# A change to a kernel

A Trainium2 kernel in raw Bass. Each change is traced through the code before it is run; then its result is given, and at the end why.

## The inputs

From the reference program:

~~~python
kernel_name = 'mk_cond_seq_d4_seqx_r8_7ae296'
~~~

The reference program's inputs, by name, type and shape:

~~~text
x: float32 [32, 128, 144]
cond_1152: float32 [32, 144]
L0_cond_g1: float32 [1]
L0_cond_g2: float32 [1]
L0_cond_qkv_w: float32 [432, 144]
L0_cond_qkv_b: float32 [432]
L0_cond_qg: float32 [1]
L0_cond_kg: float32 [1]
L0_cond_proj_w: float32 [144, 144]
L0_cond_proj_b: float32 [144]
L0_cond_fc1_w: float32 [576, 144]
L0_cond_fc1_b: float32 [576]
L0_cond_fc2_w: float32 [144, 576]
L0_cond_fc2_b: float32 [144]
L0_cond_ada_w: float32 [864, 144]
L0_cond_ada_b: float32 [864]
L1_cond_w_qkv: float32 [144, 432]
L1_cond_b_qkv: float32 [432]
L1_cond_w_proj: float32 [144, 144]
L1_cond_b_proj: float32 [144]
L1_cond_w_fc1: float32 [144, 576]
L1_cond_b_fc1: float32 [576]
L1_cond_w_fc2: float32 [576, 144]
L1_cond_b_fc2: float32 [144]
L1_cond_w_ada: float32 [144, 864]
L1_cond_b_ada: float32 [864]
L2_cond_qkv_w: float32 [144, 432]
L2_cond_qkv_b: float32 [432]
L2_cond_out_w: float32 [144, 144]
L2_cond_out_b: float32 [144]
L2_cond_w1: float32 [144, 576]
L2_cond_b1: float32 [576]
L2_cond_w2: float32 [576, 144]
L2_cond_b2: float32 [144]
L2_cond_ada_w: float32 [144, 864]
L2_cond_ada_b: float32 [864]
L3_cond_qkv_w: float32 [144, 432]
L3_cond_qkv_b: float32 [432]
L3_cond_proj_w: float32 [144, 144]
L3_cond_proj_b: float32 [144]
L3_cond_fc1_w: float32 [144, 576]
L3_cond_fc1_b: float32 [576]
L3_cond_fc2_w: float32 [576, 144]
L3_cond_fc2_b: float32 [144]
L3_cond_ada_w: float32 [144, 864]
L3_cond_ada_b: float32 [864]
~~~

## The kernel

This version passes the check below. Parts that the changes do not touch are left out, as marked.

~~~python
from contextlib import ExitStack
import concourse.bass as bass
from concourse import mybir
F32 = mybir.dt.float32
BF16 = mybir.dt.bfloat16
ALU = mybir.AluOpType
ACT = mybir.ActivationFunctionType
AX_X = mybir.AxisListType.X
LAYERS = 4
KINDS = "aaat"
SEQS, TOK, DIM = 32, 128, 144
HEADS = 16
# ... lines 13 to 18 left out
GB = 4
GT = GB * TOK
GROUPS = SEQS // GB
QKM = 96
QKT = 2 * DIM // QKM
FCT = 5
# ... lines 25 to 31 left out
CHUNKS = HEADS // CH
STEPS = GB * CHUNKS
AHEAD = 3 * CHUNKS
# ... lines 35 to 53 stand in the diff
    flips = ["T1_0", "T1_1"] if nxt else []
    qk = ["QK0", "QK1", "QK2"] if nxt == "a" else []
    tok = ["Q0", "Q1", "Q2", "Q3"] if nxt == "t" else []
    vals = ["V0", "V1"] if nxt == "a" else []
    maxT = ["mT0", "mT1"] if nxt == "a" else []
    if this is None:
        return flips + qk + tok + vals + maxT
    if this == "a":
        start = ["mT2", "mT3"] + flips + qk[:1] + ["OD0"] + qk[1:] + ["OD1"]
# ... lines 63 to 69 stand in the diff
    bank = LIN_BANK[use]
    same = [name for name in order[:order.index(use)] if LIN_BANK[name] == bank]
    if same:
        return same[-1], 0
    if this is None:
        return None, 0
# ... lines 76 to 84 stand in the diff
    "t1_done": 2, "t2_done": 2,
    "h1_ready_act": 4, "h1_ready_dve": 4, "h2_ready_act": 4, "h2_ready_dve": 4,
    "qk_done": QKT, "qk_taken": QKT, "qk_high": QKT, "qk_mid": QKT, "qk_low": QKT,
    "v_done": 2, "v_ready": 2,
    "score_done": STEPS, "max_done": STEPS, "max_high": GB, "max_low": GB,
    "mT_done": GB, "mT_copied": GB,
    "st_done": STEPS, "exp_done": STEPS, "pv_done": STEPS,
    "o_copied": GB, "o_tok_done": GB, "o_recip": GB, "o_normed": GB, "o_flip_done": GB, "oT_ready": GB,
    "proj_done": 2, "proj_gated": 2, "x_attn": 2,
    "fc1_done": 2 * FCT, "gelu_ready": 2 * FCT, "fc2_done": 2, "mlp_gated": 2, "x_mlp": 2,
    "mods1": 2, "mods2": 2,
    "tok_done": GB, "tok_ready": GB, "tok_prod": GB, "tok_scores": GB, "tok_max": GB, "tok_less": GB,
# ... lines 97 to 99 left out
}
PER_GROUP_DMA = {"parts_stored": 3, "stack_loaded": 6, "m_loaded0": 2, "m_loaded1": 2, "m_loaded2": 2,
                 "m_loaded3": 2, "gates_loaded": 2,
# ... lines 103 to 108 stand in the diff
        self.seqs = range(h * n, (h + 1) * n)
        self.here = slice(h * n, (h + 1) * n)
        self.tokens = slice(h * n * TOK, (h + 1) * n * TOK)
# ... lines 112 to 117 left out
class Group:
    def __init__(self, base, reg=None):
        self.base, self.reg = base, reg
    def plus(self, n):
        return Group(self.base + n, self.reg)
    def times(self, n, more=0):
        whole = self.base * n + more
        return whole if self.reg is None else self.reg * n + whole
    @property
    def is_first(self):
        return self.reg is None and self.base == 0
    def in_layer(self, n):
        if self.reg is None:
            return (self.base % GROUPS) * n
        return self.reg * n + (self.base % GROUPS) * n
def blocks_kernel(nc, t, out):
    ctx = ExitStack()
    with ctx:
        def sb(name, shape, dt=F32):
            return ctx.enter_context(nc.sbuf_tensor(name, shape, dt))
# ... lines 138 to 140 left out
        w_h = [sb(f"w_h{l}", [128, W_COLS]) for l in range(LAYERS)]
        w_h_rem = [sb(f"w_h_rem{l}", [128, W_COLS], BF16) for l in range(LAYERS)]
        w_o = [sb(f"w_o{l}", [128, DIM]) for l in range(LAYERS)]
        w_o_rem = [sb(f"w_o_rem{l}", [REM + 1, DIM]) for l in range(LAYERS)]
        w_f2 = [sb(f"w_f2{l}", [128, FCT, DIM]) for l in range(LAYERS)]
        mod_main = sb("mod_main", [128, LAYERS, 4, SEQS])
        mod_rem = sb("mod_rem", [REM_ROWS, LAYERS, 4, SEQS])
# ... lines 148 to 159 left out
        hT = [sb(f"hT{i}", [128, GT]) for i in range(2)]
# ... lines 161 to 186 left out
        gelu = sb("gelu", [128, FCT, GT])
# ... lines 188 to 195 left out
        mod_last = norm2[0:REM, :].rearrange("p (l i b) -> p l i b", l=LAYERS, i=4)
# ... lines 197 to 204 left out
        tok_less = p_room[:, n0:2 * n0].rearrange("p (i n) -> p i n", i=2)
        tok_o = p_room[:, 2 * n0:2 * n0 + 4 * DIM].rearrange("p (i n) -> p i n", i=4)
# ... lines 207 to 212 stand in the diff
        c_exp_rem = sb("c_exp_rem", [REM, 2, SEQS])
        silu = sb("silu", [128, SEQS])
        silu_rem = sb("silu_rem", [REM + 1, SEQS])
        w_ada = [q_room[:, l * 6 * DIM:(l + 1) * 6 * DIM] for l in range(LAYERS)]
        flat = gelu[:, :, :].rearrange("p t n -> p (t n)")
        gate_rows = flat[0:SEQS, 0:LAYERS * 2 * DIM].rearrange("b (l n) -> b l n", l=LAYERS)
        w_ada_rem = [raw_room[0:REM + 1, l * 6 * DIM:(l + 1) * 6 * DIM] for l in range(LAYERS - 1)]
        w_ada_rem.append(flat[0:REM + 1, LAYERS * 2 * DIM:(LAYERS * 2 + 6) * DIM])
        w_stage = [k_room[:, l * W_COLS:(l + 1) * W_COLS] for l in range(LAYERS)]
# ... lines 222 to 233 left out
        gates_dram = nc.dram_tensor("gates_dram", [LAYERS, 2, SEQS, DIM], F32, kind="Internal").ap()
        mix_dram = nc.dram_tensor("mix_dram", [GB, HEADS, TOK, HD], F32, kind="Internal").ap()
        S = {name: ctx.enter_context(nc.semaphore(name)) for name in [*PER_GROUP, *PER_GROUP_DMA]}
        setup = {name: ctx.enter_context(nc.semaphore("set_" + name)) for name in (
            "x", "weights_first", "weights", "stage_clear", "staged", "split", "c", "ada0", "ada1", "ada2", "ada3", "gain", "const", "ones",
            "clear", "c_exp", "silu", "mods_done", "mods_kept", "gates_kept", "gates_stored", "picks", "carrier", "out")}
        block = ctx.enter_context(nc.Block())
        def need(eng, name, group, k, ago=0):
            unit = 1 if name in PER_GROUP else 16
            if name in TOKEN_ONLY:
                group = group.plus(-FIRST_TOKEN_GROUP)
            n = PER_GROUP[name] if name in PER_GROUP else PER_GROUP_DMA[name]
            value = group.times(unit * n, unit * (n * (1 - ago) + k + 1))
            if group.reg is None and value <= 0:
                return
            eng.wait_ge(S[name], value)
        def start_with(eng, names):
            for name in names:
                eng.sem_inc(S[name], PER_GROUP[name] if name in PER_GROUP else 16 * PER_GROUP_DMA[name])
        def layers(eng, body):
            for l in range(LAYERS):
# ... lines 255 to 260 stand in the diff
            return ("v_done", 1) if kinds[0] == "a" else ("tok_done", GB - 1)
        @block.sync
        def _(eng):
# ... lines 264 to 266 left out
            for l in range(LAYERS):
# ... lines 268 to 274 left out
            eng.wait_ge(setup["gates_kept"], LAYERS)
# ... lines 276 to 283 left out
            def load_stack(J):
                for i, (part, ready) in enumerate(((part_high, "qk_high"), (part_mid, "qk_mid"),
# ... lines 286 to 316 left out
            def load_max(J, b):
                need(eng, "mT_copied", J, b)
# ... lines 319 to 321 left out
            first = Group(0)
            load_gates(first, 0)
            load_stack(first)
            load_max(first, 0)
            load_max(first, 1)
            def body(G, l, nxt):
                if KINDS[l] == "a":
                    load_max(G, 2)
                    load_max(G, 3)
                else:
                    for b in range(GB):
                        mix(G, b)
                if nxt is not None and KINDS[nxt] == "a":
                    load_stack(G.plus(1))
                    load_max(G.plus(1), 0)
                    load_max(G.plus(1), 1)
                need(eng, "x_mlp", G, 1)
                eng.sem_inc(setup["carrier"], 1)
                if l == LAYERS - 1:
                    at = G.in_layer(GB)
                    eng.dma_start(out[bass.ds(at, GB)].rearrange("b t d -> t b d"), x[:, bass.ds(at, GB), :])\
                       .then_inc(setup["out"], 16)
                if nxt is not None:
                    load_gates(G.plus(1), nxt)
            layers(eng, body)
            eng.wait_ge(setup["out"], 16 * GROUPS)
        @block.gpsimd
        def _(eng):
# ... lines 350 to 374 left out
            def mods_of(J, l, i):
                need(eng, ("h1_ready_act", "h2_ready_act")[i], J, 3, ago=1)
                need(eng, ("h1_ready_dve", "h2_ready_dve")[i], J, 3, ago=1)
# ... lines 378 to 383 left out
            def rstd_of(J, i, h=0):
                piece = Piece(i, h)
                need(eng, ("n1_var", "n2_var")[i], J, piece.var + 2)
                need(eng, ("n1_ready", "n2_ready")[i], J, piece.normed, ago=1)
                eng.tensor_tensor(rstd[i][:, piece.here], var[i][:, piece.here], neg_half[:, piece.here], ALU.pow)\
                   .then_inc(S[("n1_rstd", "n2_rstd")[i]], 1)
# ... lines 390 to 407 left out
            eng.wait_ge(setup["mods_kept"], 2 * LAYERS + 1)
            eng.wait_ge(setup["const"], CONSTS)
# ... lines 410 to 424 stand in the diff
                mods_of(G, l, 1)
                if nxt and KINDS[nxt] == "a":
                    lows(G.plus(1))
                rstd_of(G, 1, 0)
# ... lines 429 to 438 stand in the diff
                eng.dma_start(x[:, h * n:(h + 1) * n, :], t["x"][h * n:(h + 1) * n].rearrange("b t d -> t b d"))\
                   .then_inc(setup["x"], 16)
            eng.dma_start(part_of[:, :], t["part_of"]).then_inc(setup["staged"], 16)
            eng.wait_ge(setup["stage_clear"], 1)
            for l in range(LAYERS):
# ... lines 444 to 449 left out
                eng.dma_start(w_h[l][:, :], t[f"h_w{l}"][0:128, :]).then_inc(done, 16)
# ... lines 451 to 456 left out
            eng.activation(c_exp[:, 0, :], cT[:, :], ACT.Exp, scale=-1.0).then_inc(setup["c_exp"], 1)
            eng.activation(c_exp_rem[:, 0, :], cT_rem[0:REM, :], ACT.Exp, scale=-1.0)\
               .then_inc(setup["c_exp"], 1)
            for l in range(LAYERS):
# ... lines 461 to 466 stand in the diff
                name, k = h_read_by(i, kinds)
                need(eng, name, J, k, ago=1)
                need(eng, ("h1_parts", "h2_parts")[i], J, (3, 7)[i], ago=1)
                bank = lin[LIN_BANK[("T1_0", "T2_0")[i]]]
                for b in range(2):
                    eng.activation(hT_last[i][:, b * TOK:(b + 1) * TOK], bank[0:REM_ROWS, b * 256 + TOK:(b + 1) * 256],
                                   ACT.Identity, bias=mods_rem[i][:, 0, b:b + 1],
                                   scale=mods_rem[i][:, 1, b:b + 1])\
                       .then_inc(S[("h1_ready_act", "h2_ready_act")[i]], 1)
                for b in range(2):
                    eng.activation(hT[i][:, b * TOK:(b + 1) * TOK], bank[:, b * 256:b * 256 + TOK], ACT.Identity,
                                   bias=mods[i][:, 0, b:b + 1], scale=mods[i][:, 1, b:b + 1])\
                       .then_inc(S[("h1_ready_act", "h2_ready_act")[i]], 1)
# ... lines 480 to 482 left out
            def head_norms(J):
# ... lines 484 to 486 left out
                eng.activation(norm_y[:, 0, :], norm_t[:, 0, :], ACT.Exp, scale=-0.5)\
                   .then_inc(S["norm_exp"], 1)
            def high(J, l, T):
# ... lines 490 to 497 left out
                eng.activation(part_high[:, T, :], src, ACT.Copy).then_inc(S["qk_high"], 1)
            def values(J, h):
# ... lines 500 to 503 left out
                eng.activation(v_aug[:, 2 * h:2 * h + 2, :, 0:HD],
                               bank[:, 0:2 * DIM].rearrange("p (b h d) -> p b h d", b=2, d=HD), ACT.Copy)\
                   .then_inc(S["v_ready"], 1)
            def copy_max(J, b):
                need(eng, "mT_done", J, b)
                need(eng, f"m_loaded{b}", J, 1, ago=1)
                eng.activation(max_T[:, b, :], lin_b[LIN_BANK[f"mT{b}"]][0:2 * HEADS, 0:TOK], ACT.Copy)\
                   .then_inc(S["mT_copied"], 1)
# ... lines 512 to 518 left out
            def copy_oT(G, b):
                need(eng, "o_flip_done", G, b)
                if b == 0:
                    need(eng, "proj_done", G, 1, ago=1)
                bank = lin[LIN_BANK[f"OD{b}"]]
                eng.activation(oT_rem[0:REM, b * TOK:(b + 1) * TOK], bank[0:REM, TOK:2 * TOK], ACT.Copy)
                eng.activation(oT[:, b * TOK:(b + 1) * TOK], bank[:, 0:TOK], ACT.Copy).then_inc(S["oT_ready"], 1)
            def token_qkv(J, b):
                need(eng, "tok_done", J, b)
                need(eng, "tok_weighted", J, b, ago=1)
                eng.activation(tok_qkv[:, b, :], lin[LIN_BANK[f"Q{b}"]][:, 0:3 * DIM], ACT.Copy)\
                   .then_inc(S["tok_ready"], 1)
            def token_exp(J, b):
                need(eng, "tok_less", J, b)
                eng.activation(tok_e[:, b % 2, :], tok_less[:, b % 2, :], ACT.Exp, scale=float(HD) ** -0.5)\
                   .then_inc(S["tok_exp"], 1)
            eng.wait_ge(setup["gates_stored"], 16)
            eng.wait_ge(setup["ones"], ONES)
            eng.wait_ge(setup["const"], CONSTS)
            first = Group(0)
            modulated(first, 0)
            for T in range(QKT):
                squares(first, T)
            head_norms(first)
            for T in range(QKT):
                high(first, 0, T)
            values(first, 0)
# ... lines 546 to 552 stand in the diff
                    if i >= PBUFS:
                        need(eng, "pv_done", G, i - PBUFS)
                    else:
                        need(eng, "pv_done", G, i - PBUFS + STEPS, ago=1)
                    eng.activation(probs[:, i % PBUFS, :], st_bank[i % 2][:, :], ACT.Exp, scale=float(HD) ** -0.5)\
                       .then_inc(S["exp_done"], 1)
                    if i == 5:
                        copy_max(G, 3)
                    if i == 7 and nxt is not None:
                        modulated(G.plus(1), 0, kinds)
                    if i in (9, 11, 13) and kinds[1] == "a":
                        if nxt == 0:
                            squares(G.plus(1), (i - 9) // 2)
                        else:
                            high(G.plus(1), nxt, (i - 9) // 2)
                    if i >= 6 and i % 4 == 2:
# ... lines 569 to 579 stand in the diff
                    token_exp(G, 2)
                    token_exp(G, 3)
                    copy_oT(G, 0)
                    copy_oT(G, 1)
                    if nxt is not None:
                        modulated(G.plus(1), 0, kinds)
# ... lines 586 to 593 stand in the diff
                        for T in range(QKT):
                            high(G.plus(1), 0, T)
                elif kinds[1] == "t":
                    for b in range(GB):
                        token_qkv(G.plus(1), b)
                for h in range(2):
                    half = slice(h * GT // 2, (h + 1) * GT // 2)
                    need(eng, "fc2_done", G, h, ago=1)
                    for T in range(FCT):
# ... lines 603 to 610 stand in the diff
                elif kinds[1] == "t":
                    token_exp(G.plus(1), 0)
                    token_exp(G.plus(1), 1)
            layers(eng, body)
        @block.vector
        def _(eng):
            start_with(eng, ("h1_parts", "h2_parts", "n1_stats", "n1_aggr", "n1_var", "n1_ready", "n2_stats", "n2_aggr", "n2_var",
                             "n2_ready", "h1_ready_dve", "h2_ready_dve", "qk_taken", "qk_mid", "max_done",
                             "max_high", "max_low", "o_recip", "o_normed", "proj_gated", "x_attn",
                             "mlp_gated", "x_mlp", "tok_prod", "tok_scores", "tok_max", "tok_less", "tok_sum",
                             "tok_recip", "tok_values", "tok_normed", "qk_rest", "norm_max", "norm_y2", "norm_t", "norm_y", "qk_scaled"))
            eng.memset(k_room[:, :], 0.0).then_inc(setup["stage_clear"], 1)
# ... lines 623 to 628 stand in the diff
            eng.tensor_scalar(c_exp_rem[:, 1, :], c_exp_rem[:, 0, :], 1.0, None, ALU.add).then_inc(setup["silu"], 1)
            eng.memset(silu_rem[:, :], 1.0).then_inc(setup["silu"], 1)
# ... lines 631 to 646 left out
            for l in range(LAYERS):
# ... lines 648 to 659 left out
            eng.wait_ge(setup["staged"], 16 * (1 + 3 * LAYERS))
            for l in range(LAYERS):
# ... lines 662 to 679 left out
            eng.wait_ge(setup["mods_done"], LAYERS + 1)
            eng.tensor_copy(mod_rem[:, :, :, :].rearrange("p l i b -> p (l i b)"), lin[0][0:REM_ROWS, :])\
               .then_inc(setup["mods_kept"], 1)
            eng.wait_ge(setup["split"], 7 * LAYERS)
            eng.memset(k_room[:, :].bitcast(BF16), -1.0).then_inc(setup["ones"], 1)
            eng.wait_ge(setup["mods_kept"], 2 * LAYERS + 1)
            def stand_alone(eng):
                eng.sem_inc(setup["carrier"], 1)
# ... lines 688 to 694 stand in the diff
                stand_alone(eng)
                for b in piece.seqs:
# ... lines 697 to 716 left out
            def normalise(J, l, i, h=0):
                pre, piece = ("n1", "n2")[i], Piece(i, h)
                need(eng, pre + "_rstd", J, piece.rstd)
                need(eng, ("t1_done", "t2_done")[i], J, 1 if i == 0 else h, ago=1)
                for b in piece.seqs:
                    src = x[:, bass.ds(J.in_layer(GB) + b, 1), :].rearrange("p o d -> p (o d)")
                    if l == 0:
                        ins = eng.tensor_scalar(normed[i][:, b, :], src, rstd[i][:, b:b + 1], None, ALU.mult)
                    else:
                        ins = eng.tensor_scalar(normed[i][:, b, :], src, moments[i][:, b, 0:1], rstd[i][:, b:b + 1],
                                                ALU.subtract, ALU.mult)
                    ins.then_inc(S[pre + "_ready"], 1)
                need(eng, pre + "_ready", J, piece.normed)
                n = len(piece.seqs)
                eng.tensor_copy(normed_last[i][:, piece.here, :].rearrange("p b (o n) -> p b o n", n=REM),
                                normed[i][:, piece.here, 128:DIM].rearrange("p b (o n) -> p b o n", o=1)
                                .broadcast_to([128, n, COPIES, REM])).then_inc(S[pre + "_ready"], 1)
            def modulated(J, i, kinds="aa"):
                need(eng, ("mods1", "mods2")[i], J, 1)
                need(eng, ("t1_done", "t2_done")[i], J, 1)
                name, k = h_read_by(i, kinds)
                need(eng, name, J, k, ago=1)
                ready = S[("h1_ready_dve", "h2_ready_dve")[i]]
                bank = lin[LIN_BANK[("T1_1", "T2_1")[i]]]
# ... lines 741 to 745 left out
                for b in range(2, 4):
                    c = (b - 2) * 256
                    eng.tensor_scalar(hT[i][:, b * TOK:(b + 1) * TOK], bank[:, c:c + TOK],
                                      mods[i][:, 1, b:b + 1], mods[i][:, 0, b:b + 1], ALU.mult, ALU.add)\
                       .then_inc(ready, 1)
            def last_parts(J, i, h=0):
                done, other, piece = ("h1_parts", "h2_parts")[i], ("h2_parts", "h1_parts")[i], Piece(i, h)
                k, tok = piece.parts, piece.tokens
                if i == 0 or h == 0:
                    need(eng, ("h1_ready_act", "h2_ready_act")[i], J, 1)
                if i == 0 or h == 1:
                    need(eng, ("h1_ready_dve", "h2_ready_dve")[i], J, 1)
                if i == 1 and h == 0:
                    need(eng, "fc1_done", J, 2 * FCT - 1, ago=1)
                eng.tensor_copy(hT_rem[i][0:BIAS_ROW, tok], hT_last[i][0:BIAS_ROW, tok])
                eng.tensor_copy(hT_rem[i][MID_ROW:REM_ROWS, tok], hT_last[i][MID_ROW:REM_ROWS, tok])\
# ... lines 762 to 765 left out
                eng.tensor_tensor(h_rest[MID_ROW:REM_ROWS, tok], hT_last[i][MID_ROW:REM_ROWS, tok],
                                  hT_rem[i][MID_ROW:REM_ROWS, tok], ALU.subtract).then_inc(S[done], 1)
                need(eng, done, J, k + 1)
                eng.tensor_copy(hT_rem[i][MID_ROW:REM_ROWS, tok], h_rest[MID_ROW:REM_ROWS, tok])\
                   .then_inc(S[done], 1)
                need(eng, done, J, k + 2)
                eng.tensor_tensor(hT_rem[i][LOW_ROW:REM_ROWS, tok], h_rest[LOW_ROW:REM_ROWS, tok],
                                  hT_rem[i][LOW_ROW:REM_ROWS, tok], ALU.subtract).then_inc(S[done], 1)
# ... lines 774 to 803 left out
            def mid(J, l, T):
                need(eng, "qk_high", J, T)
# ... lines 806 to 822 left out
            def maximum(J, i):
                b, c = divmod(i, CHUNKS)
                need(eng, "score_done", J, i)
                if c == 0:
                    need(eng, "max_low", J, b, ago=1)
                eng.tensor_reduce(maxima[:, b, CH * c:CH * c + CH],
                                  score_bank[i % 2][:, :].rearrange("p (h k) -> p h k", h=CH), AX_X, ALU.max)\
                   .then_inc(S["max_done"], 1)
# ... lines 831 to 837 left out
            def divide(G, b):
                need(eng, "o_tok_done", G, b)
                o = o_bank[b % 2][:, :].rearrange("p (h r) -> p h r", r=32)
                if b >= 2:
                    need(eng, "o_normed", G, b - 2)
                    need(eng, "o_flip_done", G, b - 2)
                else:
                    need(eng, "o_normed", G, b + 2, ago=1)
                    need(eng, "o_flip_done", G, b + 2, ago=1)
                eng.reciprocal(o_recip[:, b % 2, :].rearrange("p (h r) -> p h r", r=1), o[:, :, HD:HD + 1])\
                   .then_inc(S["o_recip"], 1)
                need(eng, "o_recip", G, b)
                eng.tensor_tensor(o_tok[:, b % 2, :].rearrange("p (h d) -> p h d", d=HD), o[:, :, 0:HD],
                                  o_recip[:, b % 2, :].rearrange("p (h r) -> p h r", r=1)
                                  .broadcast_to([128, HEADS, HD]), ALU.mult).then_inc(S["o_normed"], 1)
            def residual(G, h, which):
                done, gated_name, x_name, use = (
                    ("proj_done", "proj_gated", "x_attn", "PJ"), ("fc2_done", "mlp_gated", "x_mlp", "M"))[which]
                need(eng, done, G, h)
                if h == 0 and which == 0:
                    need(eng, "gates_loaded", G, 1)
                if which == 0:
                    need(eng, "x_mlp", G, h, ago=1)
                    need(eng, "n1_ready", G, GB - 1)
                else:
                    need(eng, "x_attn", G, h)
                    need(eng, "n2_ready", G, Piece(1, h).normed)
                eng.tensor_tensor(gated[:, h, :], lin[LIN_BANK[f"{use}{h}"]][:, 0:2 * DIM],
                                  gates[:, which, 2 * h:2 * h + 2, :].rearrange("p b n -> p (b n)"), ALU.mult)\
                   .then_inc(S[gated_name], 1)
                need(eng, gated_name, G, h)
                xs = x[:, bass.ds(G.in_layer(GB) + 2 * h, 2), :].rearrange("p b n -> p (b n)")
                eng.tensor_tensor(xs, xs, gated[:, h, :], ALU.add).then_inc(S[x_name], 1)
            def token_scores(J, b):
                need(eng, "tok_ready", J, b)
# ... lines 873 to 916 left out
                                  .broadcast_to([128, HEADS, HD]), ALU.mult).then_inc(S["tok_normed"], 1)
            eng.wait_ge(setup["x"], 64)
# ... lines 919 to 926 stand in the diff
            fit(first)
            for T in range(QKT):
                mid(first, 0, T)
            for i in range(AHEAD):
# ... lines 931 to 937 stand in the diff
                    for i in range(AHEAD, STEPS):
# ... lines 939 to 946 stand in the diff
                    divide(G, 0)
                    if take:
                        take(J, nxt, 0)
                        take(J, nxt, 1)
# ... lines 951 to 961 stand in the diff
                    token_values(G, 0)
# ... lines 963 to 971 stand in the diff
                        last_parts(J, 0)
                    residual(G, 0, 0)
# ... lines 974 to 992 stand in the diff
                elif kinds[1] == "t":
# ... lines 994 to 1000 stand in the diff
                             "pv_done", "o_tok_done", "o_flip_done", "proj_done", "fc1_done", "fc2_done",
                             "tok_done", "norm_done", "spread_done"))
            def bank_of(use, J, this, nxt):
                before, turns = use_before(use, this, nxt)
                if before is not None:
                    _, name, k = LIN_USES[before]
                    need(eng, name, J, k, ago=(use in OF_NEXT) - (before in OF_NEXT) + turns)
                return lin[LIN_BANK[use]]
            eng.wait_ge(setup["silu"], 7)
            for l in range(LAYERS):
# ... lines 1011 to 1023 left out
            eng.wait_ge(setup["mods_kept"], 2 * LAYERS)
            eng.matmul(lin[0][0:REM_ROWS, :], copier[:, :], mod_last[:, :, :, :].rearrange("p l i b -> p (l i b)"),
                       start=True, stop=True).then_inc(setup["mods_done"], 1)
            def flip_rows(J, i, h, **turn):
                use = ("T1_", "T2_")[i] + str(h)
                need(eng, ("n1_ready", "n2_ready")[i], J, Piece(i, 0 if i == 0 else h).ready)
                bank = bank_of(use, J, **turn)
                for b in (0, 1):
                    src = normed[i][:, 2 * h + b, :]
                    eng.transpose(bank[:, b * 256:b * 256 + TOK], src[:, 0:128], ident[:, :])
                    ins = eng.transpose(bank[0:REM_ROWS, b * 256 + TOK:(b + 1) * 256],
                                        normed_last[i][:, 2 * h + b, :], ident[:, :])
                ins.then_inc(S[("t1_done", "t2_done")[i]], 1)
            def queries_keys(J, l, T, **turn):
                if T == 0:
                    need(eng, "h1_ready_act", J, 3)
                    need(eng, "h1_ready_dve", J, 3)
                bank = bank_of(f"QK{T}", J, **turn)[0:QKM, :]
                cols = slice(W_QK + T * QKM, W_QK + (T + 1) * QKM)
                eng.matmul(bank, w_h[l][:, cols], hT[0][:, :], start=True, stop=False)
# ... lines 1044 to 1047 left out
            def head_norms(J):
                need(eng, "exp_done", J, STEPS - 1, ago=1)
# ... lines 1050 to 1061 left out
            def values(J, l, h, **turn):
                bank = bank_of(f"V{h}", J, **turn)
                for b in range(2):
                    tok = slice((2 * h + b) * TOK, (2 * h + b + 1) * TOK)
                    o = bank[:, b * DIM:(b + 1) * DIM]
                    cols = slice(W_V, W_V + DIM)
                    eng.matmul(o, hT[0][:, tok], w_h[l][:, cols], start=True, stop=False)
                    ins = eng.matmul(o, hT_rem[0][:, tok], w_h_rem[l][:, cols], start=False, stop=True)
                ins.then_inc(S["v_done"], 1)
            def scores(J, i):
# ... lines 1072 to 1078 left out
                tok = slice(b * TOK, (b + 1) * TOK)
                for j in range(CH):
                    h = CH * c + j
                    ins = eng.matmul(score_bank[i % 2][:, j * TOK:(j + 1) * TOK], q_stack[0:SCORE_ROWS, h, tok],
                                     k_stack[0:SCORE_ROWS, h, tok], start=True, stop=True)
                ins.then_inc(S["score_done"], 1)
            def flip_max(J, b, **turn):
                need(eng, "max_low", J, b)
                bank_of(f"mT{b}", J, **turn)
# ... lines 1088 to 1090 left out
            def shifted_scores(G, i):
# ... lines 1092 to 1094 left out
                if i >= 2:
                    need(eng, "exp_done", G, i - 2)
                else:
                    need(eng, "exp_done", G, i - 2 + STEPS, ago=1)
                tok = slice(b * TOK, (b + 1) * TOK)
                for j in range(CH):
                    h = CH * c + j
                    ins = eng.matmul(st_bank[i % 2][:, j * TOK:(j + 1) * TOK], k_stack[:, h, tok],
                                     q_stack[:, h, tok], start=True, stop=True)
                ins.then_inc(S["st_done"], 1)
            def weighted_values(G, i):
                b, c = divmod(i, CHUNKS)
                need(eng, "exp_done", G, i)
                if c == 0:
                    need(eng, "v_ready", G, b // 2)
# ... lines 1110 to 1124 left out
            def flip_o(G, b, **turn):
# ... lines 1126 to 1131 left out
                bank = bank_of(f"OD{b}", G, **turn)
# ... lines 1133 to 1135 left out
            def token_qkv(J, l, b, **turn):
                if b == 0:
                    need(eng, "h1_ready_act", J, 3)
                    need(eng, "h1_ready_dve", J, 3)
                bank = bank_of(f"Q{b}", J, **turn)
                tok = slice(b * TOK, (b + 1) * TOK)
                eng.matmul(bank[:, 0:3 * DIM], hT[0][:, tok], w_h[l][:, 0:3 * DIM], start=True, stop=False)
                if b == 0:
                    need(eng, "h1_parts", J, 3)
                eng.matmul(bank[:, 0:3 * DIM], hT_rem[0][:, tok], w_h_rem[l][:, 0:3 * DIM], start=False, stop=True)\
                   .then_inc(S["tok_done"], 1)
            def project(G, l, h, **turn):
                need(eng, "oT_ready", G, 2 * h + 1)
                bank = bank_of(f"PJ{h}", G, **turn)
                for b in range(2):
                    tok = slice((2 * h + b) * TOK, (2 * h + b + 1) * TOK)
                    o = bank[:, b * DIM:(b + 1) * DIM]
                    eng.matmul(o, oT[:, tok], w_o[l][:, :], start=True, stop=False)
                    ins = eng.matmul(o, oT_rem[:, tok], w_o_rem[l][:, :], start=False, stop=True)
                ins.then_inc(S["proj_done"], 1)
            def up(G, l, h, **turn):
                tok = slice(h * GT // 2, (h + 1) * GT // 2)
                def product(T, w, act, **flags):
                    cols = slice(W_F1 + T * 128, W_F1 + T * 128 + FCM[T])
# ... lines 1160 to 1171 stand in the diff
            def down(G, l, b, **turn):
                h = b // 2
                if b % 2 == 0:
                    bank_of(f"M{h}", G, **turn)
                o = lin[LIN_BANK[f"M{h}"]][:, (b % 2) * DIM:(b % 2 + 1) * DIM]
                for T in range(FCT):
                    if b % 2 == 0:
                        need(eng, "gelu_ready", G, h * FCT + T)
                    k = 128 if T < FCT - 1 else FCM[T] + 1
                    ins = eng.matmul(o, gelu[0:k, T, b * TOK:(b + 1) * TOK], w_f2[l][0:k, T, :], start=T == 0,
                                     stop=T == FCT - 1)
                if b % 2:
                    ins.then_inc(S["fc2_done"], 1)
            eng.wait_ge(setup["weights_first"], 16 * 5)
            eng.wait_ge(setup["split"], 7 * LAYERS)
            eng.wait_ge(setup["clear"], 1)
            eng.wait_ge(setup["mods_kept"], 2 * LAYERS + 1)
            eng.wait_ge(setup["gates_kept"], LAYERS)
            eng.wait_ge(setup["ones"], ONES)
# ... lines 1191 to 1193 left out
            first = Group(0)
            flip_rows(first, 0, 0, **start)
            flip_rows(first, 0, 1, **start)
            for T in range(QKT):
                queries_keys(first, 0, T, **start)
            head_norms(first)
            spread_norms(first)
            values(first, 0, 0, **start)
            values(first, 0, 1, **start)
            for i in range(AHEAD):
                scores(first, i)
            flip_max(first, 0, **start)
            flip_max(first, 1, **start)
            def body(G, l, nxt):
                J = G.plus(1)
                turn = dict(this=KINDS[l], nxt=None if nxt is None else KINDS[nxt])
                this, nxt_kind = turn["this"], turn["nxt"]
                if this == "a":
                    flip_max(G, 2, **turn)
                    for i in range(STEPS + LAG):
                        if i < STEPS:
                            shifted_scores(G, i)
                            if i + AHEAD < STEPS:
                                scores(G, i + AHEAD)
# ... lines 1218 to 1221 left out
                        if i == 6 and nxt is not None:
                            flip_rows(J, 0, 0, **turn)
                            flip_rows(J, 0, 1, **turn)
# ... lines 1225 to 1236 left out
                else:
                    flip_o(G, 0, **turn)
                    flip_o(G, 1, **turn)
                    if nxt is not None:
                        flip_rows(J, 0, 0, **turn)
                        flip_rows(J, 0, 1, **turn)
                    project(G, l, 0, **turn)
# ... lines 1244 to 1252 stand in the diff
                    for b in range(GB):
# ... lines 1254 to 1279 stand in the diff
            layers(eng, body)
def kernel(**inputs):
# ... lines 1282 to 1321 left out
~~~

## The check

Each version is built for the chip and then run in the instruction-level simulator with its race detector on. The run must end, and the outputs must be finite and agree with the reference within bounds. A version can fail by a data race, a semaphore race, a deadlock, NaN or inf, wrong values, a read of memory that it has not written, or a refusal by the build. The simulator fills memory that was never written with NaN and refuses most reads of bytes that still belong to an earlier tile.

## Change 1, to the kernel above

~~~diff
--- before.py
+++ after.py
@@ -35,19 +35,18 @@
 LAG = 2
 PBUFS = 4
 LIN_USES = {
-    "mT2": (0, "mT_copied", 2), "mT3": (1, "mT_copied", 3),
     "T1_0": (0, "h1_ready_act", 3), "T1_1": (1, "h1_ready_dve", 3),
     "QK0": (1, "qk_taken", 0), "QK1": (1, "qk_taken", 1), "QK2": (0, "qk_taken", 2),
     "OD0": (0, "oT_ready", 0), "OD1": (1, "oT_ready", 1), "PJ0": (0, "proj_gated", 0),
-    "OD2": (1, "oT_ready", 2), "V0": (0, "v_ready", 0), "T2_0": (1, "h2_ready_act", 3),
-    "OD3": (0, "oT_ready", 3), "PJ1": (0, "proj_gated", 1), "V1": (1, "v_ready", 1),
-    "Q0": (0, "tok_ready", 0), "Q1": (1, "tok_ready", 1), "Q2": (0, "tok_ready", 2), "Q3": (1, "tok_ready", 3),
-    "M0": (1, "mlp_gated", 0), "T2_1": (0, "h2_ready_dve", 3), "M1": (1, "mlp_gated", 1),
-    "mT0": (0, "mT_copied", 0), "mT1": (0, "mT_copied", 1),
+    "OD2": (1, "oT_ready", 2), "V0": (0, "v_ready", 0), "OD3": (1, "oT_ready", 3), "PJ1": (1, "proj_gated", 1),
+    "T2_0": (0, "h2_ready_act", 3), "V1": (1, "v_ready", 1),
+    "Q0": (1, "tok_ready", 0), "Q1": (0, "tok_ready", 1), "Q2": (1, "tok_ready", 2), "Q3": (0, "tok_ready", 3),
+    "T2_1": (1, "h2_ready_dve", 3), "M0": (0, "mlp_gated", 0), "M1": (0, "mlp_gated", 1),
+    "mT0": (1, "mT_copied", 0), "mT1": (1, "mT_copied", 1), "mT2": (1, "mT_copied", 2), "mT3": (1, "mT_copied", 3),
 }
 for _h in range(2):
     for _T in range(FCT):
-        LIN_USES[f"F{_h}{_T}"] = (_T % 2, "gelu_ready", _h * FCT + _T)
+        LIN_USES[f"F{_h}{_T}"] = ((_T + _h) % 2, "gelu_ready", _h * FCT + _T)
 LIN_BANK = {name: use[0] for name, use in LIN_USES.items()}
 OF_NEXT = {"T1_0", "T1_1", "QK0", "QK1", "QK2", "Q0", "Q1", "Q2", "Q3", "V0", "V1", "mT0", "mT1"}
 def uses_of(this, nxt):
@@ -63,7 +62,7 @@
     else:
         start = ["OD0", "OD1"] + flips
     hidden = [[f"F{h}{T}" for T in range(FCT)] for h in range(2)]
-    return (start + ["PJ0", "OD2"] + vals[:1] + ["T2_0", "OD3", "PJ1"] + vals[1:] + tok + hidden[0] + ["M0", "T2_1"]
+    return (start + ["PJ0", "OD2"] + vals[:1] + ["OD3", "PJ1", "T2_0"] + vals[1:] + tok + hidden[0] + ["T2_1", "M0"]
             + hidden[1] + ["M1"] + maxT)
 def use_before(use, this, nxt):
     order = uses_of(this, nxt)
@@ -76,9 +75,10 @@
     return [name for name in uses_of("a", this) if LIN_BANK[name] == bank][-1], 1
 W_QK, W_V, W_F1 = 0, 2 * DIM, 3 * DIM
 W_COLS = 3 * DIM + HIDDEN
-ONES = 5 + 1
+ONES = 6 + 1
 CONSTS = 4 + 1 + QKM // HEADS + 2 + 1 + 1
 PER_GROUP = {
+    "exp_table": 1, "gelu_table": 1,
     "n1_stats": GB, "n1_aggr": GB, "n1_var": 3, "n1_rstd": 1, "n1_ready": GB + 1,
     "n2_stats": GB, "n2_aggr": GB, "n2_var": 6, "n2_rstd": 2, "n2_ready": GB + 2,
     "h1_parts": 4, "h2_parts": 8,
@@ -103,6 +103,7 @@
                  "mixed_stored": 4, "mixed0": 1, "mixed1": 1, "mixed2": 1, "mixed3": 1}
 TOKEN_ONLY = {name for name in [*PER_GROUP, *PER_GROUP_DMA] if name.startswith(("tok_", "mixed"))}
 FIRST_TOKEN_GROUP = KINDS.index("t") * GROUPS
+GELU = [ACT.Gelu_apprx_tanh, ACT.Gelu_apprx_tanh, ACT.Gelu_apprx_tanh, ACT.Gelu]
 class Piece:
     def __init__(self, i, h):
         n = GB if i == 0 else GB // 2
@@ -207,6 +208,7 @@
         n1 = 2 * n0 + 4 * DIM
         tok_small = p_room[:, n1:n1 + 6 * HEADS].rearrange("p (i n) -> p i n", i=6)
         mixed = o_room[:, 0:GB * DIM].rearrange("p (b n) -> p b n", b=GB)
+        table_use = sb("table_use", [1, 3])
         cT = sb("cT", [128, SEQS])
         cT_rem = sb("cT_rem", [REM + 1, SEQS])
         c_exp = sb("c_exp", [128, 2, SEQS])
@@ -255,6 +257,13 @@
                 with eng.Fori(0, GROUPS - 1) as g:
                     body(Group(l * GROUPS, g), l, l)
                 body(Group(l * GROUPS + GROUPS - 1), l, l + 1 if l + 1 < LAYERS else None)
+        def layers_from_after_next(eng, body):
+            for l in range(LAYERS):
+                with eng.Fori(0, GROUPS - 2) as g:
+                    body(Group(l * GROUPS, g), l, l, l)
+                following = l + 1 if l + 1 < LAYERS else None
+                body(Group(l * GROUPS + GROUPS - 2), l, l, following)
+                body(Group(l * GROUPS + GROUPS - 1), l, following, following)
         def h_read_by(i, kinds):
             if i == 1:
                 return "fc1_done", 2 * FCT - 1
@@ -410,15 +419,15 @@
             first = Group(0)
             mods_of(first, 0, 0)
             rstd_of(first, 0)
+            rstd_of(first.plus(1), 0)
             eng.memset(q_room[:, :], 0.0).then_inc(setup["clear"], 1)
             lows(first)
-            def body(G, l, nxt):
+            def body(G, l, nxt, after):
                 if KINDS[l] == "t":
                     weight(G, 0)
                     weight(G, 1)
                 if nxt is not None:
                     mods_of(G.plus(1), nxt, 0)
-                    rstd_of(G.plus(1), 0)
                 if KINDS[l] == "t":
                     weight(G, 2)
                     weight(G, 3)
@@ -429,10 +438,12 @@
                 rstd_of(G, 1, 1)
                 if nxt == 0:
                     lows(G.plus(1))
-            layers(eng, body)
+                if after is not None:
+                    rstd_of(G.plus(2), 0)
+            layers_from_after_next(eng, body)
         @block.scalar
         def _(eng):
-            start_with(eng, ("h1_ready_act", "h2_ready_act", "qk_high", "v_ready", "mT_copied", "exp_done",
+            start_with(eng, ("exp_table", "gelu_table", "h1_ready_act", "h2_ready_act", "qk_high", "v_ready", "mT_copied", "exp_done",
                              "o_copied", "oT_ready", "gelu_ready", "tok_ready", "tok_exp", "qk_sq", "norm_ln", "norm_exp"))
             for h in range(4):
                 n = SEQS // 4
@@ -461,6 +472,10 @@
                 eng.wait_ge(setup["mods_done"], l + 1)
                 eng.activation(gate_rows[:, l, :], mod_banks[l][1][0:SEQS, 0:2 * DIM], ACT.Copy if l else ACT.Tanh)\
                    .then_inc(setup["gates_kept"], 1)
+            def first_use(name, G, func):
+                need(eng, name, G, 0, ago=1)
+                k = ("exp_table", "gelu_table").index(name)
+                eng.activation(table_use[:, 1 + k:2 + k], table_use[:, 0:1], func).then_inc(S[name], 1)
             def modulated(J, i, kinds="aa"):
                 need(eng, ("mods1", "mods2")[i], J, 1)
                 need(eng, ("t1_done", "t2_done")[i], J, 0)
@@ -546,7 +561,7 @@
             values(first, 1)
             copy_max(first, 0)
             copy_max(first, 1)
-            def exponentials(G, nxt, kinds):
+            def exponentials(G, l, nxt, kinds):
                 copy_max(G, 2)
                 for i in range(STEPS):
                     need(eng, "st_done", G, i)
@@ -569,11 +584,13 @@
                         copy_o(G, (i - 6) // 4)
                     if i >= 10 and i % 4 == 2:
                         copy_oT(G, (i - 10) // 4)
+                if nxt != 0:
+                    first_use("gelu_table", G, GELU[l])
                 copy_o(G, 3)
             def body(G, l, nxt):
                 kinds = KINDS[l] + (KINDS[nxt] if nxt is not None else "-")
                 if KINDS[l] == "a":
-                    exponentials(G, nxt, kinds)
+                    exponentials(G, l, nxt, kinds)
                     if nxt == 0:
                         head_norms(G.plus(1))
                 else:
@@ -586,8 +603,8 @@
                 copy_oT(G, 2)
                 if kinds[1] == "a":
                     values(G.plus(1), 0)
+                copy_oT(G, 3)
                 modulated(G, 1)
-                copy_oT(G, 3)
                 if kinds[1] == "a":
                     values(G.plus(1), 1)
                     if nxt == 0:
@@ -603,8 +620,8 @@
                         need(eng, "fc1_done", G, h * FCT + T)
                         m = FCM[T]
                         eng.activation(gelu[0:m, T, half], lin[LIN_BANK[f"F{h}{T}"]][0:m, 0:GT // 2],
-                                       ACT.Gelu if l == LAYERS - 1 else ACT.Gelu_apprx_tanh)\
-                           .then_inc(S["gelu_ready"], 1)
+                                       GELU[l]).then_inc(S["gelu_ready"], 1)
+                first_use("exp_table", G, ACT.Exp)
                 if kinds[1] == "a":
                     copy_max(G.plus(1), 0)
                     copy_max(G.plus(1), 1)
@@ -623,6 +640,7 @@
             for buf in (hT_rem[0], hT_rem[1], oT_rem):
                 eng.memset(buf[:, :], 1.0).then_inc(setup["ones"], 1)
             eng.memset(gelu[64:128, FCT - 1, :], 1.0).then_inc(setup["ones"], 1)
+            eng.memset(table_use[:, :], 0.0).then_inc(setup["ones"], 1)
             eng.memset(v_aug[:, :, :, :], 1.0).then_inc(setup["ones"], 1)
             eng.wait_ge(setup["c_exp"], 2)
             eng.tensor_scalar(c_exp[:, 1, :], c_exp[:, 0, :], 1.0, None, ALU.add).then_inc(setup["silu"], 1)
@@ -688,7 +706,7 @@
             def statistics(J, l, i, h=0):
                 pre, piece = ("n1", "n2")[i], Piece(i, h)
                 if i == 0:
-                    need(eng, "x_mlp", J, 1, ago=2)
+                    need(eng, "x_mlp", J, 1, ago=3)
                 else:
                     need(eng, "x_attn", J, h)
                 need(eng, pre + "_ready", J, piece.normed, ago=1)
@@ -919,8 +937,10 @@
             first = Group(0)
             statistics(first, 0, 0)
             normalise(first, 0, 0)
+            statistics(first.plus(1), 0, 0)
             modulated(first, 0)
             last_parts(first, 0)
+            normalise(first.plus(1), 0, 0)
             for T in range(QKT):
                 raw(first, T)
             head_norms(first)
@@ -931,7 +951,7 @@
                 maximum(first, i)
                 if i % CHUNKS == CHUNKS - 1:
                     split_max(first, i // CHUNKS)
-            def body(G, l, nxt):
+            def body(G, l, nxt, after):
                 J = G.plus(1)
                 kinds = KINDS[l] + (KINDS[nxt] if nxt is not None else "-")
                 if kinds[0] == "a":
@@ -939,8 +959,6 @@
                         maximum(G, i)
                     split_max(G, GB - 1)
                     if nxt is not None:
-                        statistics(J, nxt, 0)
-                        normalise(J, nxt, 0)
                         modulated(J, 0, kinds)
                         last_parts(J, 0)
                     take = mid_or_raw if kinds[1] == "a" else None
@@ -951,11 +969,11 @@
                     divide(G, 1)
                     if take:
                         take(J, nxt, 2)
+                    divide(G, 2)
                     residual(G, 0, 0)
                     statistics(G, l, 1, 0)
-                    divide(G, 2)
+                    divide(G, 3)
                     normalise(G, l, 1, 0)
-                    divide(G, 3)
                     if nxt == 0:
                         head_norms(J)
                 else:
@@ -963,9 +981,6 @@
                     token_scores(G, 2)
                     token_values(G, 1)
                     token_scores(G, 3)
-                    if nxt is not None:
-                        statistics(J, nxt, 0)
-                        normalise(J, nxt, 0)
                     token_values(G, 2)
                     if nxt is not None:
                         modulated(J, 0, kinds)
@@ -974,19 +989,26 @@
                     statistics(G, l, 1, 0)
                     token_values(G, 3)
                     normalise(G, l, 1, 0)
+                residual(G, 1, 0)
                 last_parts(G, 1, 0)
-                residual(G, 1, 0)
                 statistics(G, l, 1, 1)
                 if nxt == 0:
                     fit(J)
                     for T in range(QKT):
                         mid(J, 0, T)
+                if after is not None:
+                    statistics(G.plus(2), after, 0)
                 normalise(G, l, 1, 1)
-                residual(G, 0, 1)
+                if kinds[1] == "a":
+                    maximum(J, 0)
+                    maximum(J, 1)
+                if after is not None:
+                    normalise(G.plus(2), after, 0)
                 modulated(G, 1)
                 last_parts(G, 1, 1)
+                residual(G, 0, 1)
                 if kinds[1] == "a":
-                    for i in range(AHEAD):
+                    for i in range(2, AHEAD):
                         maximum(J, i)
                         if i % CHUNKS == CHUNKS - 1:
                             split_max(J, i // CHUNKS)
@@ -994,7 +1016,7 @@
                     token_scores(J, 0)
                     token_scores(J, 1)
                 residual(G, 1, 1)
-            layers(eng, body)
+            layers_from_after_next(eng, body)
         @block.tensor
         def _(eng):
             start_with(eng, ("t1_done", "t2_done", "qk_done", "v_done", "score_done", "mT_done", "st_done",
@@ -1160,12 +1182,13 @@
                     return eng.matmul(lin[LIN_BANK[f"F{h}{T}"]][0:FCM[T], 0:GT // 2], w[:, cols], act[:, tok], **flags)
                 need(eng, ("h2_ready_act", "h2_ready_dve")[h], G, 3)
                 for T in range(FCT):
-                    if T != 1:
+                    if T != 1 or h:
                         bank_of(f"F{h}{T}", G, **turn)
                         product(T, w_h[l], hT[1], start=True, stop=False)
                     if T == 0:
-                        bank_of(f"F{h}1", G, **turn)
-                        product(1, w_h[l], hT[1], start=True, stop=False)
+                        if h == 0:
+                            bank_of(f"F{h}1", G, **turn)
+                            product(1, w_h[l], hT[1], start=True, stop=False)
                         need(eng, "h2_parts", G, Piece(1, h).parts + 3)
                     product(T, w_h_rem[l], hT_rem[1], start=False, stop=True).then_inc(S["fc1_done"], 1)
                     yield T
@@ -1244,9 +1267,9 @@
                     flip_o(G, 2, **turn)
                 if nxt_kind == "a":
                     values(J, nxt, 0, **turn)
-                flip_rows(G, 1, 0, **turn)
                 flip_o(G, 3, **turn)
                 project(G, l, 1, **turn)
+                flip_rows(G, 1, 0, **turn)
                 if nxt_kind == "a":
                     values(J, nxt, 1, **turn)
                 elif nxt_kind == "t":
@@ -1254,26 +1277,26 @@
                         token_qkv(J, nxt, b, **turn)
                 if nxt == 0:
                     spread_norms(J)
-                for T in up(G, l, 0, **turn):
-                    pass
-                down(G, l, 0, **turn)
-                down(G, l, 1, **turn)
-                flip_rows(G, 1, 1, **turn)
                 ahead = iter(range(AHEAD))
                 def some_scores(n):
                     if nxt_kind == "a":
                         for _ in range(n):
                             scores(J, next(ahead))
+                for T in up(G, l, 0, **turn):
+                    some_scores(T in (2, 3))
+                flip_rows(G, 1, 1, **turn)
+                down(G, l, 0, **turn)
+                some_scores(1)
+                down(G, l, 1, **turn)
+                some_scores(1)
                 for T in up(G, l, 1, **turn):
                     some_scores(1)
+                down(G, l, 2, **turn)
                 some_scores(1)
-                down(G, l, 2, **turn)
-                some_scores(2)
                 if nxt_kind == "a":
                     flip_max(J, 0, **turn)
-                some_scores(1)
                 down(G, l, 3, **turn)
-                some_scores(3)
+                some_scores(2)
                 if nxt_kind == "a":
                     flip_max(J, 1, **turn)
             eng.wait_ge(setup["weights"], 16 * 5 * (LAYERS - 1))
~~~

### Trace

1. The diff, hunk by hunk:
   - `LIN_USES`: mT0..mT3 all on bank 1, T2_0 on 0, T2_1 on 1, M0 and M1 on 0, OD3 and PJ1 on 1, Q0..Q3 swapped, F by `(T+h)%2`.
   - `uses_of`: OD3, PJ1, T2_0, and T2_1 before M0.
   - `ONES` goes 5+1 to 6+1. New semaphores `exp_table` and `gelu_table`, one per group. New list `GELU` and new buffer `table_use` [1,3].
   - `layers_from_after_next`: trips 0..5 in the loop, groups 6 and 7 static.
   - GpSimd: `rstd_of` runs two groups ahead.
   - ACT: `first_use` added. copy_oT(3) moves before modulated(G,1).
   - Vector: statistics and normalise of G+2, `ago=3`, divides, residuals and the first two maxima moved.
   - Tensor: F11 is no longer opened early, flips reordered, scores spread differently.

2. Setup counts. The "ones" increments are k_room 1, three `1.0` buffers, gelu, table_use, v_aug: 1+3+1+1+1 = 7 = `ONES`. ACT waits for 7 before its first group, so `table_use` is written before `first_use` reads it. The columns 1 and 2 are separate outputs. Closed.

3. Do the bank order and the issue order agree for this=a, nxt=a? Bank 0: T1_0, OD0, QK2, PJ0, V0, T2_0, F00, F02, F04, M0, F11, F13, M1. Bank 1: mT2, mT3, T1_1, QK0, QK1, OD1, OD2, OD3, PJ1, V1, F01, F03, T2_1, F10, F12, F14, mT0, mT1. The tensor queue after the step loop issues flip_o(2), V0, flip_o(3), project 1, T2_0, V1, up 0, T2_1, M0, up 1, M1, mT0, mT1. They agree. Readers index through `LIN_BANK`, so they follow.

4. Bank 0 in group 0: T1_0 of group 1 has no earlier bank-0 use in its list, so it falls back to M1 with ago 1-0+1 = 2. The wait is mlp_gated >= 2+2*(-1)+2 = 2, which the starting increment already meets. The real last user is V0 of the setup. Is its ACT read ordered? `weighted_values(G, 0)` waits for `v_ready` index 0, and with LAG 2 it falls before i=6, where T1_0 is flipped. Closed by that wait.

5. Statistics two ahead. `need(eng, "x_mlp", J, 1, ago=3)` with J=G+2 is the MLP write of G-1, the same as ago 2 for G+1 before. For J=0 and 1 the values are -2 and 0, skipped. In the loop, g=0 gives 2, met by the start. Indices: base 2 plus g up to 5 is group 7. Base 8l+6 plus 2 is group 0 of the next layer, with `after` that layer. normed[0] is overwritten only after `t1_done` of G+1, and that group's flips are issued in body G at i=6. rstd waits for n1_ready of the previous group. In the setup, rstd of group 1 precedes the "clear" memset, but vector's statistics of group 1 do not wait for "clear". Closed.

6. Moved maxima and scores. Score calls: 2 in up 0, 1, 1, 5 in up 1, 1, 2 = 12. PSUM banks of 512 fp32 suggest CH=4, CHUNKS=4, AHEAD=12, the old sum 5+1+2+1+3 also being 12. Vector's maximum(J,0) and (J,1) wait for scores issued at T=2 and T=3 of up 0, before flip_rows(G,1,1). That flip waits on normalise(G,1,1), which vector runs before the maxima. scores(J,4) in up 1 waits for maximum(J,2), which sits behind residual(G,0,1), which waits for fc2_done 0, already issued. F11 waits for mlp_gated 0 from the same residual. No cycle.

7. Divides: divide(G,2) before residual(G,0,0) needs o_tok_done 2, and V0, the first tensor use waiting on that residual, comes after flip_o(2), which itself needs divide 2. The tensor lines that issue o_tok_done are left out, but they must precede flip_o(2). divide(G,3) likewise must precede flip_o(3). Closed.

8. `first_use` counts. It waits `need(eng, name, G, 0, ago=1)`. With n=1 and k=0 the value is group + (1*(1-1)+0+1) = group + 1. `start_with` gives each name 1. So the wait for group G needs one increment from every earlier group 0..G-1.

9. `exp_table`: `first_use("exp_table", G, ACT.Exp)` stands unconditionally in the body. At group 0 wait 1 with sem 1, then 2. At group 7 wait 8 with sem 8. At group 31 wait 32 with sem 32. Closed.

10. `gelu_table`: the call is under `if nxt != 0:` inside `exponentials`. ACT uses `layers`, whose loop is `body(Group(l * GROUPS, g), l, l)` for g in 0..6. For l=0, nxt is 0, so the guard is false and groups 0..6 make no increment. Then `body(Group(7), 0, 1)`: nxt=1, the guard is true, and the wait is for 7+1 = 8. The semaphore holds 1.

11. Can anything else raise it? It is a new name. Its only increments are `start_with` (PER_GROUP value 1) and `first_use` itself, after its own wait. Unchanged lines cannot name it. `need` skips only values <= 0, and 8 is not. So ACT stops at group 7 of layer 0, before `copy_o(G, 3)`.

12. Consequence: no `o_copied` index 3 for group 7, so o_tok_done 3 does not come, vector waits in divide(G,3), tensor in flip_o(3), and sync in `need(eng, "x_mlp", G, 1)`. Nothing frees ACT.

13. Weighing: bank order, the statistics lead and the score spread close. The gelu_table count is short by seven on every schedule, and no earlier fault was found in groups 0..6. The forecast is a hang at the last group of layer 0, on ACT's wait for `gelu_table` >= 8.

Verdict before the run: it deadlocks (chance of passing: 3 in 100).

### Result

The version deadlocked.

~~~text
DeadlockException: Deadlock detected!
simulate(): machine quiescent with 26 timeline(s) still parked — deadlock:
  Core 0: ACT waits for an instruction of its own.
  The program has branches, so an instruction said to be still to come may never run.
  Core 0: ACT is stuck at I-1588 (Activation, kernel.py:478): gelu_table (Sem101) is 1 and must be >= 8. ACT I-1588 (Activation, kernel.py:478) would add 1, but ACT is stuck a
~~~

## Trying a fix

Step 10 found it: the message's ACT wait at I-1588, `gelu_table` 1 against 8, is the group 7 call, seven increments short. A repair owes one increment per attention group; calling after `head_norms(G.plus(1))` supplies it when `nxt == 0` and keeps the GELU touch behind that `ACT.Exp`.

~~~diff
--- before.py
+++ after.py
@@ -594,4 +594,5 @@
                     if nxt == 0:
                         head_norms(G.plus(1))
+                        first_use("gelu_table", G, GELU[l])
                 else:
                     token_exp(G, 2)
~~~

Groups 0 to 6 now add one each, so group 7 finds 8 and group 23 finds 24. The token layer neither waits on the name nor adds to it. The new call waits only on ACT's own previous increment, so it adds no cycle between engines. The remaining risk is a race or a bank fault in the moved statistics, flips or scores of layers 1 to 3, which the early stop hid; the printed waits suggest none. Chance of passing: 88 in 100.

The patched version passed the check.

The run confirms the count: the patched version passes in the simulator (not run on a chip). The patch cures the fault and keeps every part of the change. Removing the guard `if nxt != 0:` inside `exponentials` would also mend the count, but in layer 0 it would put the Gelu call ahead of the `ACT.Exp` of `head_norms`. The moved statistics and scores passed together; no run tested them alone.

## Why change 1 failed

The deciding rule comes from the code's wait formula in `need`: the count comes from the group number, and with one increment per group and `ago=1` it is reached only if the earlier groups have supplied one increment each. Before the change neither the semaphore nor the wait existed, so these lines needed no protection. A chip would hang too (not run): the Trainium skill's page "Debugging Trainium Hangs" lists an unsatisfiable semaphore wait as a cause of hangs, and no other instruction raises this one.

The trace in hindsight. The forecast was right, and steps 8, 10 and 11 decided it. One detail of step 12 is false: sync does not reach `need(eng, "x_mlp", G, 1)`. At group 7 `nxt` is 1, an attention layer, so sync first has to pass `load_max(G.plus(1), 0)`, which waits for `mT_copied` of group 8, and ACT would make that copy only later in the body where it is stuck. The verdict does not rest on this. Recounted: ones 7, scores 2+1+1+5+1+2 = 12, `mlp_gated` wait 2, `x_mlp` values -2, 0 and 2.

Steps 4, 6, 7 and 12 rest partly on left-out lines: where `weighted_values` is called, the wait inside `scores`, and what gives `o_tok_done` and lets `flip_o` go. The failing run stops at group 7 of layer 0, so it says little about layer changes. The patched version keeps the new bank order, statistics lead and score spread, which settles the doubts of steps 4, 6 and 7 for the check; where the tensor and vector engines park in step 12 stays unprinted. `o_tok_done` stands in the tensor engine's own `start_with` list, so the tensor engine more likely parks at its instruction for `o_tok_done` 3 than in `flip_o(3)`; if that instruction stands ahead of `project(G, l, 0)`, vector parks already in `residual(G, 0, 0)`. The trace named no second fault, and the run of the patched version showed none.

To carry over. When a per-group semaphore is added with a wait computed from the group number, check that the groups which the wait counts supply their increments on every branch, here both `nxt == 0` and `nxt != 0`, and work the count out at the last group of the first layer.
